# Windowed correlation attention followed by top-4 routed gated experts, in chunks

A Trainium2 kernel in raw Bass, and a series of changes to it. Each change is traced through the code, then its result is given.

Each engine runs its own program, and in the main loop they all walk the same Python list `steps` once per chunk of 512 tokens. The tensor engine transposes and scores head groups, mixes values and runs the expert matmuls; the scalar engine does the table functions and several PSUM copies; the vector engine builds operands and combines banks; GpSimd masks the damping tiles and applies the gates. The eight PSUM banks `H1`, `H3`, `Y`, `S0`, `S1`, `U`, `TA` and `TB` are reused throughout, `TB` by several kinds of step in turn. Ordering comes from `Count` semaphores: each starts with `per` increments, and `after(c, k)` is `c * per + (per + k + 1)`, so a negative `k` names work of the chunk before.

## The inputs

The reference program's inputs, by name, type and shape:

~~~text
L0_attn_x: float32 [8, 256, 128]
L0_attn_Wg: float32 [128, 128]
L0_attn_bg: float32 [128]
L0_attn_Wv: float32 [128, 128]
L0_attn_bv: float32 [128]
L0_attn_Wo: float32 [128, 128]
L0_attn_bo: float32 [128]
L0_ffn_Wg: float32 [128, 32]
L0_ffn_W1: float32 [32, 128, 64]
L0_ffn_W2: float32 [32, 64, 128]
L0_ffn_W3: float32 [32, 128, 64]
L0_ffn_Ws1: float32 [128, 128]
L0_ffn_Ws2: float32 [128, 128]
L0_ffn_Ws3: float32 [128, 128]
~~~

## The kernel

This version passes the check below. Parts that the changes do not touch are left out, as marked.

~~~python
import numpy as np
import concourse.bass as bass
from concourse import mybir
from contextlib import ExitStack
P = 128
def windowed_attention_and_routed_experts(nc, tokens_in, project_in, bias_in, out_bias_in, attn_out_in,
                                          up_in, down_in, tokens_out):
    f32, f32r = mybir.dt.float32, mybir.dt.float32r
    ALU = mybir.AluOpType
    ACT = mybir.ActivationFunctionType
    AX = mybir.AxisListType
    TILES = tokens_in.shape[1]
    D = tokens_in.shape[2]
    HEADS, HD = 16, 8
    SEQ_TILES = 2
    BANDS = SEQ_TILES + 1
    EXPERTS = 32
    TOP = 4
    PAIRS = up_in.shape[1]
    CHUNK_TILES = 4
    CHUNK = CHUNK_TILES * P
    CHUNKS = TILES // CHUNK_TILES
    SEQS = CHUNK_TILES // SEQ_TILES
    QUAD = 4
    GROUPS = SEQS * HEADS // QUAD
    CHUNK_HEADS = GROUPS * QUAD
    GPS = GROUPS // SEQS
    SLOTS = 32
    TERMS = 3 * HD
    CAPACITY = 4 * (TILES * P * TOP) // EXPERTS
    SEQ = SEQ_TILES * P
    LN_EPS, CORR_EPS = 1e-5, 1e-8
    G_RING, L_RING, T_RING, ACT_RING = 4, 2, 4, 3
    PROJ = project_in.shape[1]
    ctx = ExitStack()
    with ctx:
        def sb(name, shape, dt=f32):
            return ctx.enter_context(nc.sbuf_tensor(name, shape, dt))
        def pb(name):
            return ctx.enter_context(nc.psum_tensor(name, [P, 512], f32))
        def sem(name):
            return ctx.enter_context(nc.semaphore(name))
        class Count:
            def __init__(self, name, per):
                self.sem, self.per = sem(name), per
            def after(self, c, k):
                return c * self.per + (self.per + k + 1)
        x = sb("x", [P, TILES, D])
# ... lines 49 to 54 left out
        UP_PIECES = 1 if PAIRS < 4 else 4
        up_bounds = [PAIRS * i // UP_PIECES for i in range(UP_PIECES + 1)]
        STAGE = max(b - a for a, b in zip(up_bounds, up_bounds[1:]))
# ... lines 58 to 64 left out
        values = sb("values", [P, TILES, D])
        g_hi = sb("g_hi", [P, TILES, D], f32r)
        g_lo = sb("g_lo", [P, TILES, D])
        half_log = sb("half_log", [P, TILES, HEADS])
        gates = sb("gates", [P, TILES, EXPERTS])
        ident = sb("ident", [P, P])
        ones = sb("ones", [P, P])
        causal = sb("causal", [P, P])
        behind = sb("behind", [P, P])
        y_sb = sb("y_sb", [P, CHUNK])
        turned = y_sb
        turned_log = sb("turned_log", [P, 2 * P])
        pairs_tm = sb("pairs_tm", [P, 2, SEQ_TILES, HEADS, SLOTS])
        v32 = [sb(f"v32_{s}", [P, SEQ_TILES, HEADS, SLOTS]) for s in range(SEQS)]
        key_log = [sb(f"key_log{s}", [P, SEQ_TILES, HEADS]) for s in range(SEQS)]
        def room(buf, at, rows, cols):
            flat = buf[:, :, :].rearrange("p a b -> p (a b)")
            return flat[:, at * CHUNK:at * CHUNK + rows * cols].rearrange("p (a b) -> p a b", b=cols)
        pairs_T = [sb(f"pairs_T{i}", [P, 2, SEQ], f32r) for i in range(2)]
        row_log = [sb(f"row_log{i}", [P, SEQ_TILES, QUAD, P]) for i in range(L_RING)]
        damp = [sb(f"damp{i}", [P, BANDS, P]) for i in range(T_RING)]
        corr = [sb(f"corr{i}", [P, QUAD, BANDS * P]) for i in range(2)]
        corr2 = [sb("corr2_0", [P, QUAD, BANDS * P]), room(genes, 0, QUAD, BANDS * P)]
        mixed = room(xn, 0, 2, SEQ_TILES * P)
        sums = [sb(f"sums{s}", [P, 2, SEQ_TILES, HEADS, HD + 1]) for s in range(SEQS)]
# ... lines 90 to 126 left out
        f_flat = corr2[1][:, :, :].rearrange("p a b -> p (a b)")
        fresh_row = f_flat[:, 0:512].rearrange("p (t e) -> p t e", e=EXPERTS)
        fresh_expert = f_flat[:, 512:1024].rearrange("p (e t) -> p e t", t=TILES)
        H1, H3, Y, S0, S1, U, TA, TB = (pb(n) for n in ("H1", "H3", "Y", "S0", "S1", "U", "TA", "TB"))
        S = [S0, S1]
        gates_dram = nc.dram_tensor("gates_dram", (EXPERTS, TILES * P), f32, kind="Internal").ap()
        logs_dram = nc.dram_tensor("logs_dram", (TILES, HEADS, P), f32, kind="Internal").ap()
        steps = []
        def add(kind, k, n):
            if 0 <= k < n:
                steps.append((kind, k))
        HALF = CHUNK_HEADS // 2
        LAST = HALF + 6
        DENSE = 11
        pair_at = [[] for _ in range(LAST)]
        for p in range(1, PAIRS):
            pair_at[min(p * HALF // DENSE if p < DENSE else HALF + (p - DENSE), LAST - 1)].append(p)
        add("up", 0, PAIRS)
        add("build", 0, SEQS)
        add("pair_turn", 0, GROUPS)
        add("damp", 0, CHUNK_HEADS)
        add("damp", 1, CHUNK_HEADS)
        for t in range(LAST):
            for p in pair_at[t]:
                add("up", p, PAIRS)
                add("gate", p - 1, PAIRS)
            for s in range(SEQS):
                if t == (s + 1) * GPS * 2 + 2:
                    add("weigh", s, SEQS)
            if t % 2 == 0:
                add("pair_turn", t // 2 + 1, GROUPS)
            else:
                add("mix_turn", (t - 3) // 2, GROUPS)
            add("score", 2 * t, CHUNK_HEADS)
            add("damp", 2 * t + 2, CHUNK_HEADS)
# ... lines 162 to 219 left out
        NORM_STEPS = 8
# ... lines 221 to 225 left out
        def last_use(k, ring, per):
            return next(j for j in range(k - 1, k - 1 - per, -1) if (j % per) % ring == k % ring)
        def tb(kind, k):
            return tb_uses.index((kind, k))
        block = ctx.enter_context(nc.Block())
        @block.sync
        def _(sp):
# ... lines 233 to 257 left out
            with sp.Fori(0, CHUNKS) as c:
                for kind, k in steps:
                    if kind == "damp" and k % QUAD == 0:
# ... lines 261 to 265 left out
                        sp.dma_start(row_log[g % L_RING][:, :, :, :],
                                     src.partition_broadcast(P)).then_inc(log_ld[g % L_RING], 16)
                    if kind == "up" and k >= 1:
                        slot = (k - 1) % G_RING
                        sp.wait_ge(gated_done.sem, gated_done.after(c, k - 1 - G_RING))
                        for half in range(2):
                            row = gates_dram[2 * (k - 1) + half, bass.ds(c * CHUNK, CHUNK)]
                            sp.dma_start(gate_row[slot][half * 64:(half + 1) * 64, :],
                                         row.partition_broadcast(64)).then_inc(gate_ld[slot], 16)
                sp.wait_ge(summed.sem, summed.after(c, 0))
                sp.dma_start(tokens_out[:, bass.ds(c * CHUNK_TILES, CHUNK_TILES), :],
                             x[:, bass.ds(c * CHUNK_TILES, CHUNK_TILES), :]).then_inc(stored, 16)
            sp.wait_ge(stored, 16 * CHUNKS)
        @block.gpsimd
        def _(pool):
            n = [0]
            def chain(ins):
                n[0] += 1
                ins.then_inc(filled, 1)
                pool.wait_ge(filled, n[0])
            chain(nc.gpsimd.memset(ident[:, :], 0.0))
            nc.gpsimd.affine_select(out=ident[:, :], in_=ident[:, :], compare_op=ALU.not_equal, fill=1.0, base=0,
# ... lines 288 to 291 left out
            nc.gpsimd.affine_select(out=behind[:, :], in_=ones[:, :], compare_op=ALU.is_ge, fill=0.0, base=0,
                                    pattern=[[-1, P]], channel_multiplier=1).then_inc(made, 1)
            nc.gpsimd.memset(pairs_tm[:, :, :, :, :], 0.0).then_inc(filled, 1)
            n[0] += 1
            for s in range(SEQS):
                nc.gpsimd.memset(v32[s][:, :, :, :], 0.0).then_inc(filled, 1)
                n[0] += 1
            pool.wait_ge(filled, n[0])
            for s in range(SEQS):
                ins = nc.gpsimd.memset(v32[s][:, :, :, HD:HD + 1], 1.0)
                n[0] += 1
                ins.then_inc(filled, 1)
            for i in range(UP_PIECES):
                a, b = up_bounds[i], up_bounds[i + 1]
                pool.wait_ge(up_hi_done, i + 1)
                nc.gpsimd.tensor_tensor(up_lo[:, a:b, :, :], up_stage[:, i % 2, 0:b - a, :, :],
                                        up_hi[:, a:b, :, :].bitcast(f32), ALU.subtract).then_inc(up_lo_done, 1)
            pool.wait_ge(filled, n[0])
            pool.sem_inc(zeroed, 1)
            for count in (windowed, gated_done):
                pool.sem_inc(count.sem, count.per)
            pool.wait_ge(filled, n[0])
            outside = pool.to_reg(-1.0)
            def go():
                pool.sem_inc(let_on, 1)
            with pool.Fori(0, CHUNKS) as c:
                for kind, k in steps:
                    if kind == "damp":
                        pool.wait_ge(damped.sem, damped.after(c, k))
                        go()
                        t = damp[k % T_RING]
                        nc.gpsimd.affine_select(out=t[:, 0:3:2, :], in_=t[:, 0:3:2, :], compare_op=ALU.is_ge,
                                                fill=outside, base=0, pattern=[[0, 2], [1, P]], channel_multiplier=-1)
                        nc.gpsimd.affine_select(out=t[:, 1, :], in_=t[:, 1, :], compare_op=ALU.is_ge,
                                                fill=outside, base=0, pattern=[[-1, P]],
                                                channel_multiplier=1).then_inc(windowed.sem, 1)
                    if kind == "gate" and k >= 1:
                        slot = (k - 1) % G_RING
                        uses = (PAIRS - 1) // G_RING
                        pool.wait_ge(glu_done.sem, glu_done.after(c, k))
                        pool.wait_ge(gate_ld[slot], c * (32 * uses) + 32 * ((k - 1) // G_RING + 1))
                        pool.wait_ge(down_done.sem, down_done.after(c, last_use(k, ACT_RING, PAIRS)))
                        nc.gpsimd.tensor_tensor(hidden[k % ACT_RING][:, :], glu[k % 2][:, :],
                                                gate_row[slot][:, :], ALU.mult).then_inc(gated_done.sem, 1)
        @block.scalar
        def _(act):
            act.wait_ge(var_ready, 1)
            nc.scalar.activation(std[:, :], var_eps[:, :], ACT.Sqrt).then_inc(std_ready, 1)
            for q in range(CHUNKS):
                act.wait_ge(xT_turned, q + 1)
                nc.scalar.activation(xT[:, q * CHUNK:(q + 1) * CHUNK], S[q % 2][:, :], ACT.Copy).then_inc(xT_kept, 1)
            for q in range(2):
                act.wait_ge(genes_kept, (q + 1) * TILES // 2)
                r = slice(q * TILES // 2, (q + 1) * TILES // 2)
                nc.scalar.activation(squares[:, r, :], genes[:, r, :], ACT.Square).then_inc(squared, 1)
            act.wait_ge(norm2_ready, 1)
            nc.scalar.activation(norm[:, :, :], norm2[:, :, :], ACT.Sqrt).then_inc(norm_ready, 1)
            act.wait_ge(clamped, 1)
            nc.scalar.activation(log_norm[:, :, :], norm[:, :, :], ACT.Ln, scale=CORR_EPS ** -0.5).then_inc(logged, 1)
            act.wait_ge(shifted, 1)
            nc.scalar.activation(prob, logits[:, :, :], ACT.Exp).then_inc(prob_ready, 1)
            for i in range(UP_PIECES):
                a, b = up_bounds[i], up_bounds[i + 1]
                act.wait_ge(up_ld[i % 2], 16 * (i // 2 + 1))
                nc.scalar.activation(up_hi[:, a:b, :, :], up_stage[:, i % 2, 0:b - a, :, :],
                                     ACT.Copy).then_inc(up_hi_done, 1)
            act.wait_ge(logs_turned, 1)
            nc.scalar.activation(turned_log[:, :], TB[:, 0:2 * P], ACT.Copy).then_inc(logs_kept, 1)
            act.wait_ge(gates_turned, 1)
            nc.scalar.activation(turned[:, :], TA[:, :], ACT.Copy).then_inc(gates_kept, 1)
            for count in (damped, squared2, pair_kept, mix_kept, silu_done, y_kept):
                act.sem_inc(count.sem, count.per)
            with act.Fori(0, CHUNKS) as c:
                def keep_pairs(g):
                    act.wait_ge(pair_turned.sem, pair_turned.after(c, g))
                    act.wait_ge(scored.sem, scored.after(c, QUAD * (g - 2) + QUAD - 1))
                    nc.scalar.activation(pairs_T[g % 2][:, :, :], TA[:, :].rearrange("p (w q) -> p w q", w=2),
                                         ACT.Copy).then_inc(pair_kept.sem, 1)
                def square(k):
                    g, h = k // QUAD, k % QUAD
                    act.wait_ge(correlated.sem, correlated.after(c, k))
                    act.wait_ge(mix_done.sem, mix_done.after(c, g - 2))
                    nc.scalar.activation(corr2[g % 2][:, h, :], corr[g % 2][:, h, :], ACT.Square,
                                         scale=0.5).then_inc(squared2.sem, 1)
                for kind, k in steps:
                    if kind == "pair_turn":
                        keep_pairs(k)
                    if kind == "damp":
                        g, h = k // QUAD, k % QUAD
                        s = g // GPS
                        if h == 0:
                            act.wait_ge(log_ld[g % L_RING], c * (16 * GROUPS // L_RING) + 16 * (g // L_RING + 1))
                            act.wait_ge(built.sem, built.after(c, s))
                        act.wait_ge(correlated.sem, correlated.after(c, k - T_RING))
                        head = (g % GPS) * QUAD + h
                        rows = row_log[g % L_RING]
                        nc.scalar.activation(damp[k % T_RING][:, 0:2, :], rows[:, :, h, :], ACT.Tanh,
                                             bias=key_log[s][:, 0, head:head + 1])
                        nc.scalar.activation(damp[k % T_RING][:, 2, :], rows[:, 1, h, :], ACT.Tanh,
                                             bias=key_log[s][:, 1, head:head + 1]).then_inc(damped.sem, 1)
                    if kind == "score" and k >= 1:
                        square(k - 1)
                    if kind == "score" and k == CHUNK_HEADS - 1:
                        square(k)
                    if kind == "mix":
                        act.wait_ge(mix_done.sem, mix_done.after(c, k))
                        act.wait_ge(tb_written.sem, tb_written.after(
                            c, tb("mix_turn", k - 1) if k else tb("mix_turn", GROUPS - 1) - len(tb_uses)))
                        nc.scalar.activation(mixed[:, :, :].rearrange("p a b -> p (a b)"), U[:, :],
                                             ACT.Copy).then_inc(mix_kept.sem, 1)
                    if kind == "plain":
                        act.wait_ge(tb_written.sem, tb_written.after(c, tb("plain", k)))
                        act.wait_ge(norm_step.sem, norm_step.after(c, NORM_STEPS * (k + 1) - 1 - NORM_STEPS * SEQS))
                        nc.scalar.activation(plain[k][:, :, :, :].rearrange("p a b c -> p (a b c)"),
                                             TB[:, 0:SEQ_TILES * HEADS * (HD + 1)],
                                             ACT.Copy).then_inc(tb_read.sem, 1)
                    if kind == "up":
                        act.wait_ge(up1_done.sem, up1_done.after(c, k))
                        act.wait_ge(glu_done.sem, glu_done.after(c, last_use(k, 2, PAIRS)))
                        nc.scalar.activation(silu[k % 2][:, :], H1[:, :], ACT.Silu).then_inc(silu_done.sem, 1)
                    if kind == "attend":
                        act.wait_ge(tb_written.sem, tb_written.after(c, tb("attend", k)))
                        nc.scalar.activation(attended_T[:, :], TB[:, 0:SEQ], ACT.Copy).then_inc(tb_read.sem, 1)
                    if kind == "finish":
                        act.wait_ge(down_done.sem, down_done.after(c, PAIRS - 1))
                        act.wait_ge(tb_written.sem, tb_written.after(c, tb("finish", 0) - len(tb_uses)))
                        nc.scalar.activation(y_sb[:, :], Y[:, :], ACT.Copy).then_inc(y_kept.sem, 1)
        @block.vector
        def _(dve):
            n = [0]
            def chain(ins):
                n[0] += 1
                ins.then_inc(v_step, 1)
                dve.wait_ge(v_step, n[0])
# ... lines 426 to 515 left out
            dve.wait_ge(prob_ready, 1)
            chain(nc.vector.tensor_reduce(per_tile[0][:, :], prob, AX.X, ALU.add))
            chain(nc.vector.reciprocal(per_tile[2][:, :], per_tile[0][:, :]))
            share_b = per_tile[2][:, :].unsqueeze(2).to_broadcast([P, TILES, EXPERTS])
            chain(nc.vector.tensor_tensor(above, prob, share_b, ALU.mult))
            nc.vector.tensor_tensor(gates[:, :, :], above, place, ALU.mult).then_inc(gates_ready, 1)
            for q in range(CHUNKS):
                cols = slice(q * CHUNK, (q + 1) * CHUNK)
                dve.wait_ge(xT_kept, q + 1)
                last = nc.vector.tensor_copy(x_hi[:, cols], xT[:, cols])
            chain(last)
            nc.vector.tensor_tensor(x_lo[:, :], xT[:, :], x_hi[:, :].bitcast(f32), ALU.subtract).then_inc(x_split, 1)
            for count in (built, correlated, glu_done, tb_read, fitted, attended_ready, norm_step, summed):
                dve.sem_inc(count.sem, count.per)
            dve.wait_ge(genes_ready, 1)
            dve.wait_ge(half_ready, 1)
            dve.wait_ge(zeroed, 1)
            with dve.Fori(0, CHUNKS) as c:
                for kind, k in steps:
                    if kind == "build":
                        s = k
                        rows = bass.ds(c * CHUNK_TILES + s * SEQ_TILES, SEQ_TILES)
                        dve.wait_ge(pair_turned.sem, pair_turned.after(c, s * GPS - 1))
                        dve.wait_ge(mix_done.sem, mix_done.after(c, (s + 1) * GPS - 1 - GROUPS))
                        dve.wait_ge(damped.sem, damped.after(c, (s + 1) * GPS * QUAD - 1 - CHUNK_HEADS))
                        def heads(buf):
                            return buf.rearrange("p t (h d) -> p (t h) d", d=HD)
                        def part(which, at):
                            return pairs_tm[:, which].rearrange("p t h w -> p (t h) w")[:, :, at * HD:(at + 1) * HD]
                        def twice(which, step):
                            both = pairs_tm[:, which].rearrange("p t h (j d) -> p (t h) j d", d=HD)
                            return both[:, :, 0:step + 1:step, :]
                        hi, lo = heads(g_hi[:, rows, :].bitcast(f32)), heads(g_lo[:, rows, :])
                        hi2 = hi.unsqueeze(2).to_broadcast([P, SEQ_TILES * HEADS, 2, HD])
                        for dst, src in ((twice(0, 2), hi2), (part(0, 1), lo), (twice(1, 1), hi2), (part(1, 2), lo),
                                         (v32[s][:, :, :, 0:HD].rearrange("p t h w -> p (t h) w"),
                                          heads(values[:, rows, :]))):
                            nc.vector.tensor_copy(dst, src)
                        nc.vector.tensor_copy(key_log[s][:, :, :], half_log[:, rows, :]).then_inc(built.sem, 1)
                    if kind == "score":
                        g, h = k // QUAD, k % QUAD
                        dve.wait_ge(scored.sem, scored.after(c, k))
                        dve.wait_ge(windowed.sem, windowed.after(c, k))
                        dve.wait_ge(mix_done.sem, mix_done.after(c, g - 2))
                        nc.vector.scalar_tensor_tensor(
                            out=corr[g % 2][:, h, :], in0=damp[k % T_RING][:, :, :].rearrange("p a b -> p (a b)"),
                            scalar=1.0, in1=S[k % 2][:, 0:BANDS * P], op0=ALU.add,
                            op1=ALU.mult).then_inc(correlated.sem, 1)
                    if kind == "mix_turn":
                        dve.wait_ge(tb_written.sem, tb_written.after(c, tb("mix_turn", k)))
                        s, q = k // GPS, k % GPS
                        src = TB[:, :].rearrange("p (a h w) -> p a h w", h=QUAD, w=SLOTS)[:, :, :, 0:HD + 1]
                        dst = sums[s][:, :, :, q * QUAD:(q + 1) * QUAD, :].rearrange("p a b h w -> p (a b) h w")
                        nc.vector.tensor_copy(dst, src).then_inc(tb_read.sem, 1)
                    if kind == "up":
                        dve.wait_ge(up3_done.sem, up3_done.after(c, k))
                        dve.wait_ge(silu_done.sem, silu_done.after(c, k))
                        if k == 0:
                            dve.wait_ge(down_done.sem, down_done.after(c, last_use(k, ACT_RING, PAIRS)))
                            dst = hidden[0]
                        else:
                            dve.wait_ge(gated_done.sem, gated_done.after(c, k - 3))
                            dst = glu[k % 2]
                        nc.vector.tensor_tensor(dst[:, :], silu[k % 2][:, :], H3[:, :],
                                                ALU.mult).then_inc(glu_done.sem, 1)
                    first = NORM_STEPS * k
                    def own(j):
                        dve.wait_ge(norm_step.sem, norm_step.after(c, first + j))
                    if kind == "fit":
                        dve.wait_ge(tb_read.sem, tb_read.after(c, tb("mix_turn", (k + 1) * GPS - 1)))
                        nc.vector.tensor_scalar(mean_d[:, :, :], sums[k][:, 0, :, :, HD], 1.0 / (4 * SEQ), 1.0,
                                                ALU.mult, ALU.add).then_inc(norm_step.sem, 1)
                        own(0)
                        nc.vector.reciprocal(inv[:, :, :], mean_d[:, :, :]).then_inc(fitted.sem, 1)
                    if kind == "weigh":
                        dve.wait_ge(tb_written.sem, tb_written.after(c, tb("fit", k)))
                        nc.vector.reciprocal(total[:, :], TB[:, 0:HEADS]).then_inc(tb_read.sem, 1)
                        dve.wait_ge(tb_read.sem, tb_read.after(c, tb("fit", k)))
                        dve.wait_ge(fitted.sem, fitted.after(c, k))
                        nc.vector.scalar_tensor_tensor(
                            out=alpha[:, :, :], in0=inv[:, :, :], scalar=0.25,
                            in1=total[:, :].unsqueeze(1).to_broadcast([P, SEQ_TILES, HEADS]),
                            op0=ALU.mult, op1=ALU.mult).then_inc(norm_step.sem, 1)
                        own(1)
                        M = SEQ_TILES * HEADS
                        a_b = alpha[:, :, :].rearrange("p t h -> p (t h)").unsqueeze(2).to_broadcast([P, M, HD + 1])
                        def rows(buf):
                            return buf.rearrange("p t h w -> p (t h) w")
                        first_sum, second_sum = rows(sums[k][:, 0]), rows(sums[k][:, 1])
                        nc.vector.scalar_tensor_tensor(out=rows(num[:, :, :, :]), in0=second_sum, scalar=2.0, in1=a_b,
                                                       op0=ALU.mult, op1=ALU.mult).then_inc(norm_step.sem, 1)
                        own(2)
                        nc.vector.tensor_tensor(rows(num2[:, :, :, :]), rows(num[:, :, :, :]), first_sum,
                                                ALU.add).then_inc(norm_step.sem, 1)
                        own(3)
                        nc.vector.tensor_tensor(rows(num[:, :, :, :]), rows(num2[:, :, :, :]), a_b,
# ... lines 612 to 642 left out
        def _(pe):
# ... lines 644 to 682 left out
            with pe.Fori(0, CHUNKS) as c:
                def take_tb(kind, k):
                    pe.wait_ge(tb_read.sem, tb_read.after(c, tb(kind, k) - 1))
                xs_hi, xs_lo = x_hi[:, bass.ds(c * CHUNK, CHUNK)], x_lo[:, bass.ds(c * CHUNK, CHUNK)]
                for kind, k in steps:
# ... lines 688 to 707 left out
                    if kind == "mix":
                        s, q = k // GPS, k % GPS
                        pe.wait_ge(mix_kept.sem, mix_kept.after(c, k - 1))
                        for power, src in enumerate((corr[k % 2], corr2[k % 2])):
                            if power == 0:
                                pe.wait_ge(correlated.sem, correlated.after(c, QUAD * k + QUAD - 1))
                            else:
                                pe.wait_ge(squared2.sem, squared2.after(c, QUAD * k + QUAD - 1))
                            for t in range(SEQ_TILES):
                                for h in range(QUAD):
                                    cols = slice(power * SEQ + t * P, power * SEQ + SEQ)
                                    rhs = src[:, h, 0:SEQ] if t == 0 else src[:, h, SEQ:SEQ + P]
                                    last = nc.tensor.matmul(U[h * SLOTS:(h + 1) * SLOTS, cols],
                                                            v32[s][:, t, q * QUAD + h, :], rhs,
                                                            start=(t == 0), stop=(t == 1), skip_group_check=True)
                        last.then_inc(mix_done.sem, 1)
                    if kind == "mix_turn":
                        pe.wait_ge(mix_kept.sem, mix_kept.after(c, k))
                        take_tb(kind, k)
                        for power in range(2):
                            for t in range(SEQ_TILES):
                                at = (power * SEQ_TILES + t) * P
                                last = nc.tensor.transpose(TB[:, at:at + P], mixed[:, power, t * P:(t + 1) * P], ident[:, :])
                        last.then_inc(tb_written.sem, 1)
                    if kind == "plain":
                        take_tb(kind, k)
                        W = HEADS * (HD + 1)
# ... lines 735 to 739 left out
                        nc.tensor.matmul(TB[:, W:2 * W], causal[:, :], v9[1], start=False, stop=True,
                                         skip_group_check=True).then_inc(tb_written.sem, 1)
                    if kind == "fit":
                        pe.wait_ge(fitted.sem, fitted.after(c, k))
                        take_tb(kind, k)
                        nc.tensor.matmul(TB[:, 0:HEADS], ones[:, :], inv[:, 0, :], start=True, stop=False)
                        nc.tensor.matmul(TB[:, 0:HEADS], ones[:, :], inv[:, 1, :], start=False,
                                         stop=True).then_inc(tb_written.sem, 1)
                    if kind == "attend":
                        pe.wait_ge(attended_ready.sem, attended_ready.after(c, k))
                        take_tb(kind, k)
                        for t in range(SEQ_TILES):
                            last = nc.tensor.transpose(TB[:, t * P:(t + 1) * P], attended[:, t, :], ident[:, :])
                        last.then_inc(tb_written.sem, 1)
                    if kind == "add_attended":
                        pe.wait_ge(tb_read.sem, tb_read.after(c, tb("attend", k)))
                        take_tb(kind, k)
                        for t in range(SEQ_TILES):
                            last = nc.tensor.matmul(TB[:, t * D:(t + 1) * D], attended_T[:, t * P:(t + 1) * P],
                                                    wo[:, :], start=True, stop=True, skip_group_check=True)
                        last.then_inc(tb_written.sem, 1)
                    if kind == "up":
                        pe.wait_ge(silu_done.sem, silu_done.after(c, k - 1))
                        for which, (bank, done) in enumerate(((H1, up1_done), (H3, up3_done))):
                            if which == 1:
                                pe.wait_ge(glu_done.sem, glu_done.after(c, k - 1))
                            nc.tensor.matmul(bank[:, :], up_hi[:, k, which, :], xs_hi, start=True, stop=False)
                            nc.tensor.matmul(bank[:, :], up_hi[:, k, which, :], xs_lo, start=False, stop=False)
                            nc.tensor.matmul(bank[:, :], up_lo[:, k, which, :], xs_hi, start=False,
                                             stop=True).then_inc(done.sem, 1)
                    if kind == "down":
                        if k == 0:
                            pe.wait_ge(glu_done.sem, glu_done.after(c, 0))
                            pe.wait_ge(y_kept.sem, y_kept.after(c, -1))
                        else:
                            pe.wait_ge(gated_done.sem, gated_done.after(c, k - 1))
                        nc.tensor.matmul(Y[:, :], down_w[:, k, :], hidden[k % ACT_RING][:, :], start=(k == 0),
                                         stop=(k == PAIRS - 1)).then_inc(down_done.sem, 1)
                    if kind == "finish":
                        pe.wait_ge(y_kept.sem, y_kept.after(c, 0))
                        take_tb(kind, k)
                        for t in range(CHUNK_TILES):
                            last = nc.tensor.transpose(TB[:, t * P:(t + 1) * P], y_sb[:, t * P:(t + 1) * P],
                                                       ident[:, :])
                        last.then_inc(tb_written.sem, 1)
def kernel(L0_attn_x, L0_attn_Wg, L0_attn_bg, L0_attn_Wv, L0_attn_bv, L0_attn_Wo, L0_attn_bo, L0_ffn_Wg,
           L0_ffn_W1, L0_ffn_W2, L0_ffn_W3, L0_ffn_Ws1, L0_ffn_Ws2, L0_ffn_Ws3):
    import concourse.bacc as bacc
    from concourse.bass_utils import run_bass_kernel_spmd
    B, T, D = L0_attn_x.shape
    E, _, H = L0_ffn_W1.shape
    def tiles(a):
        return a.reshape(B * T // P, P, D).transpose(1, 0, 2)
    def up_pairs(shared, experts):
        return np.concatenate([shared[:, None, :], experts.transpose(1, 0, 2).reshape(D, E // 2, 2 * H)], axis=1)
    arrays = {
# ... lines 796 to 806 left out
    args = [nc.dram_tensor(k, a.shape, mybir.dt.from_np(a.dtype), kind="ExternalInput").ap()
            for k, a in arrays.items()]
    args.append(nc.dram_tensor("tokens_out", (P, B * T // P, D), mybir.dt.float32, kind="ExternalOutput").ap())
# ... lines 810 to 813 left out
~~~

## The check

Each version is built for the chip and then run in the instruction-level simulator with its race detector on. The run must end, and the outputs must be finite and agree with the reference within bounds. A version can fail by a data race (a PSUM bank conflict among them), a semaphore race, a deadlock, NaN or inf, wrong values, a read of memory that it has not written, or a refusal by the build. The simulator fills memory that was never written with NaN and refuses most reads of bytes that still belong to an earlier tile.

## Change 1, to the kernel above

~~~diff
--- before.py
+++ after.py
@@ -306,11 +306,11 @@
                 pool.wait_ge(up_hi_done, i + 1)
                 nc.gpsimd.tensor_tensor(up_lo[:, a:b, :, :], up_stage[:, i % 2, 0:b - a, :, :],
                                         up_hi[:, a:b, :, :].bitcast(f32), ALU.subtract).then_inc(up_lo_done, 1)
-            pool.wait_ge(filled, n[0])
-            pool.sem_inc(zeroed, 1)
-            for count in (windowed, gated_done):
+            for count in (built, windowed, gated_done):
                 pool.sem_inc(count.sem, count.per)
             pool.wait_ge(filled, n[0])
+            pool.wait_ge(genes_ready, 1)
+            pool.wait_ge(half_ready, 1)
             outside = pool.to_reg(-1.0)
             def go():
                 pool.sem_inc(let_on, 1)
~~~

This change drops the GpSimd increment of `zeroed` and one wait on `filled`, adds `built` to the counts that engine pre-increments, and makes it wait for `genes_ready` and `half_ready`. Two things are to be checked: whether every wait on `zeroed` is still met by an increment, and whether `built` receives its starting `count.per` exactly once across all engines.

`dve.wait_ge(zeroed, 1)` is the last wait ahead of `with dve.Fori(0, CHUNKS) as c:`, and the diff deletes `pool.sem_inc(zeroed, 1)`, the increment it counts on. The vector engine stops there, so the `build` branch with its copy into `key_log[s]` is not entered. Its `sem_inc` calls for `built`, `correlated` and the rest stand ahead of that wait and still run.

`built` gains one per `build` step, two per chunk, so `per` is 2. The vector engine adds 2 and GpSimd now adds 2 more: the count starts at 4. At `damp` 0 the scalar engine waits for `built.after(0, 0)`, which is 0 + 2 + 0 + 1 = 3, and passes with no build done. Its wait on `correlated` for index -4 asks for 29 of the 32 already given.

The `ACT.Tanh` then takes `bias=key_log[s][:, 0, head:head + 1]` with `s` = 0 from a buffer not yet written. The missing `zeroed` would show as a deadlock only once every engine had stopped, and the scalar engine reaches this read before that: `pair_turn` 0, ahead of it in `steps`, works on the `pairs_tm` that GpSimd has set to 0.0.

Verdict: it reads memory that it has not written, or goes out of bounds.

Result: the version read memory that it had not written, or went out of bounds.

~~~text
RuntimeError: Attempt to read data for sbuf tensor key_log0 (id: 34) accessed memory that's uninitialized
~~~

## Change 2, to the kernel above

~~~diff
--- before.py
+++ after.py
@@ -74,7 +74,7 @@
         y_sb = sb("y_sb", [P, CHUNK])
         turned = y_sb
         turned_log = sb("turned_log", [P, 2 * P])
-        pairs_tm = sb("pairs_tm", [P, 2, SEQ_TILES, HEADS, SLOTS])
+        pairs_tm = sb("pairs_tm", [P, SEQ_TILES, 2, HEADS, SLOTS])
         v32 = [sb(f"v32_{s}", [P, SEQ_TILES, HEADS, SLOTS]) for s in range(SEQS)]
         key_log = [sb(f"key_log{s}", [P, SEQ_TILES, HEADS]) for s in range(SEQS)]
         def room(buf, at, rows, cols):
@@ -141,8 +141,8 @@
         pair_at = [[] for _ in range(LAST)]
         for p in range(1, PAIRS):
             pair_at[min(p * HALF // DENSE if p < DENSE else HALF + (p - DENSE), LAST - 1)].append(p)
+        add("build", 0, SEQS)
         add("up", 0, PAIRS)
-        add("build", 0, SEQS)
         add("pair_turn", 0, GROUPS)
         add("damp", 0, CHUNK_HEADS)
         add("damp", 1, CHUNK_HEADS)
@@ -359,14 +359,9 @@
             nc.scalar.activation(turned_log[:, :], TB[:, 0:2 * P], ACT.Copy).then_inc(logs_kept, 1)
             act.wait_ge(gates_turned, 1)
             nc.scalar.activation(turned[:, :], TA[:, :], ACT.Copy).then_inc(gates_kept, 1)
-            for count in (damped, squared2, pair_kept, mix_kept, silu_done, y_kept):
+            for count in (damped, squared2, silu_done, y_kept):
                 act.sem_inc(count.sem, count.per)
             with act.Fori(0, CHUNKS) as c:
-                def keep_pairs(g):
-                    act.wait_ge(pair_turned.sem, pair_turned.after(c, g))
-                    act.wait_ge(scored.sem, scored.after(c, QUAD * (g - 2) + QUAD - 1))
-                    nc.scalar.activation(pairs_T[g % 2][:, :, :], TA[:, :].rearrange("p (w q) -> p w q", w=2),
-                                         ACT.Copy).then_inc(pair_kept.sem, 1)
                 def square(k):
                     g, h = k // QUAD, k % QUAD
                     act.wait_ge(correlated.sem, correlated.after(c, k))
@@ -374,8 +369,6 @@
                     nc.scalar.activation(corr2[g % 2][:, h, :], corr[g % 2][:, h, :], ACT.Square,
                                          scale=0.5).then_inc(squared2.sem, 1)
                 for kind, k in steps:
-                    if kind == "pair_turn":
-                        keep_pairs(k)
                     if kind == "damp":
                         g, h = k // QUAD, k % QUAD
                         s = g // GPS
@@ -393,12 +386,6 @@
                         square(k - 1)
                     if kind == "score" and k == CHUNK_HEADS - 1:
                         square(k)
-                    if kind == "mix":
-                        act.wait_ge(mix_done.sem, mix_done.after(c, k))
-                        act.wait_ge(tb_written.sem, tb_written.after(
-                            c, tb("mix_turn", k - 1) if k else tb("mix_turn", GROUPS - 1) - len(tb_uses)))
-                        nc.scalar.activation(mixed[:, :, :].rearrange("p a b -> p (a b)"), U[:, :],
-                                             ACT.Copy).then_inc(mix_kept.sem, 1)
                     if kind == "plain":
                         act.wait_ge(tb_written.sem, tb_written.after(c, tb("plain", k)))
                         act.wait_ge(norm_step.sem, norm_step.after(c, NORM_STEPS * (k + 1) - 1 - NORM_STEPS * SEQS))
@@ -525,7 +512,7 @@
                 last = nc.vector.tensor_copy(x_hi[:, cols], xT[:, cols])
             chain(last)
             nc.vector.tensor_tensor(x_lo[:, :], xT[:, :], x_hi[:, :].bitcast(f32), ALU.subtract).then_inc(x_split, 1)
-            for count in (built, correlated, glu_done, tb_read, fitted, attended_ready, norm_step, summed):
+            for count in (built, pair_kept, mix_kept, correlated, glu_done, tb_read, fitted, attended_ready, norm_step, summed):
                 dve.sem_inc(count.sem, count.per)
             dve.wait_ge(genes_ready, 1)
             dve.wait_ge(half_ready, 1)
@@ -561,6 +548,16 @@
                             out=corr[g % 2][:, h, :], in0=damp[k % T_RING][:, :, :].rearrange("p a b -> p (a b)"),
                             scalar=1.0, in1=S[k % 2][:, 0:BANDS * P], op0=ALU.add,
                             op1=ALU.mult).then_inc(correlated.sem, 1)
+                    if kind == "pair_turn":
+                        dve.wait_ge(pair_turned.sem, pair_turned.after(c, k))
+                        dve.wait_ge(scored.sem, scored.after(c, QUAD * (k - 2) + QUAD - 1))
+                        nc.vector.tensor_copy(pairs_T[k % 2][:, :, :],
+                                              TA[:, :].rearrange("p (w q) -> p w q", w=2)).then_inc(pair_kept.sem, 1)
+                    if kind == "mix":
+                        dve.wait_ge(mix_done.sem, mix_done.after(c, k))
+                        dve.wait_ge(tb_written.sem, tb_written.after(
+                            c, tb("mix_turn", k - 1) if k else tb("mix_turn", GROUPS - 1) - len(tb_uses)))
+                        nc.vector.tensor_copy(mixed.rearrange("p a b -> p (a b)"), U[:, :]).then_inc(mix_kept.sem, 1)
                     if kind == "mix_turn":
                         dve.wait_ge(tb_written.sem, tb_written.after(c, tb("mix_turn", k)))
                         s, q = k // GPS, k % GPS
~~~

This change declares `pairs_tm` with `SEQ_TILES` before the pair axis, puts `build` ahead of `up`, and moves the copies into `pairs_T` and `mixed` from the scalar to the vector engine. Two things are to be checked: whether writers and readers of `pairs_tm` address the same elements under the new shape, and whether the vector engine's moved waits depend only on work that can finish before them.

`SEQ_TILES` is 2 and the pair axis is 2, so both orders declare [128, 2, 2, 16, 32] with the same strides. `part`, `twice` and any other index on `pairs_tm` give writers and readers the addresses they had.

`build` 0, now first, asks only for counts of the chunk before: `pair_turned` -1, `mix_done` -5, `damped` -17. `pair_kept` and `mix_kept` still get `per` once and one increment per copy. At `pair_turn` k ≥ 1 (t = 2k - 2) the vector engine waits for that step's `pair_turned` and for `scored` 4k - 5. The next step added is `score` 4k - 4, where it already waited on tensor work queued behind both.

At `mix` k the tensor engine needs `squared2` 4k + 3, issued at `score` 4k + 4, or at `score` 31 for the last group. Previously the scalar engine itself waited for `mix_done` at `mix` k, so those squares stand ahead of it in `steps`. `mix_turn` k - 1, at t = 2k + 1, precedes that `score` too. The moved waits name only work already queued.

Verdict: it passes the check.

Result: the version passed the check.

## Change 3, to the kernel above

~~~diff
--- before.py
+++ after.py
@@ -316,6 +316,23 @@
                 pool.sem_inc(let_on, 1)
             with pool.Fori(0, CHUNKS) as c:
                 for kind, k in steps:
+                    if kind == "build":
+                        s = k
+                        rows = bass.ds(c * CHUNK_TILES + s * SEQ_TILES, SEQ_TILES)
+                        pool.wait_ge(pair_turned.sem, pair_turned.after(c, s * GPS - 1))
+                        pool.wait_ge(mix_done.sem, mix_done.after(c, (s + 1) * GPS - 1 - GROUPS))
+                        pool.wait_ge(damped.sem, damped.after(c, (s + 1) * GPS * QUAD - 1 - CHUNK_HEADS))
+                        go()
+                        def part(which, at):
+                            return pairs_tm[:, :, which, :, at * HD:(at + 1) * HD]
+                        hi = g_hi[:, rows, :].bitcast(f32).rearrange("p t (h d) -> p t h d", d=HD)
+                        lo = g_lo[:, rows, :].rearrange("p t (h d) -> p t h d", d=HD)
+                        vals = values[:, rows, :].rearrange("p t (h d) -> p t h d", d=HD)
+                        for dst, src in ((part(0, 0), hi), (part(0, 1), lo), (part(0, 2), hi),
+                                         (part(1, 0), hi), (part(1, 1), hi), (part(1, 2), lo),
+                                         (v32[s][:, :, :, 0:HD], vals)):
+                            nc.gpsimd.tensor_copy(dst, src)
+                        nc.gpsimd.tensor_copy(key_log[s][:, :, :], half_log[:, rows, :]).then_inc(built.sem, 1)
                     if kind == "damp":
                         pool.wait_ge(damped.sem, damped.after(c, k))
                         go()
~~~

This change adds a `build` branch to the GpSimd loop that fills `pairs_tm`, `v32` and `key_log`, calls `go()` and increments `built`. Two things are to be checked: whether each `build` step has one writer of those buffers and one increment of `built` across the engines, and whether `part` indexes by `which` the axis of `pairs_tm` that its readers take for it.

The vector engine keeps its own `build` branch, so `pairs_tm`, `v32[s]` and `key_log[s]` have two writers per step and `built` two increments, while `built.after(0, 0)` is still 2 + 0 + 1 = 3 on a start of 2. GpSimd has no `up` branch and goes straight to `build` 0. The vector engine meets `up` 0 first and waits there on `up3_done` and `silu_done`.

GpSimd's one increment can therefore announce build 0 while the vector copies are still to come, and the `pair_turn` 0 transposes may read `pairs_tm`. The vector engine's first copy, into `twice(0, 2)`, has only `pair_turned.after(0, -1)` to hold it against those reads, and that is `per`, a count from before this chunk's first transpose. Its write and the tensor engine's read are unordered: a data race.

The new `part` puts `which` on axis 2, while `pairs_tm[:, which]` has it on axis 1. Both axes hold 2, so the shapes agree, but (which 1, tile 0) lands in (which 0, tile 1). That fault spoils values only; the race strikes in the first build, before outputs are compared.

Verdict: it fails with a data race.

Result: the version failed with a data race.

~~~text
RaceCondition: Single-core race (core 0)
WRITE(pairs_tm) without proper synchronization with prior op READ(pairs_tm) which is PE instruction #47, but this WRITE is only synchronized with PE instructions through #46.
Prior Instruction I-2219 :  PE Matmult wait:S[pair_kept]>=R[PE_tmp_2216] out=[dt.float32@TA_set:[[512, 128], [1, 128]]] in=[dt.float32@ident_set:[[128, 128], [1, 128]], dt.float32@pairs_tm_set:[[2048, 128], [1, 128]]] start_tensor_calc=True stop_tensor_calc=True is_transpose=True tile_size=(128, 128) tile_position=(0, 0) 
Current Instruction I-1606 : DVE TensorCopy out=[dt.float32@pairs_tm_set:[[2048, 128], [16, 64], [1, 8]]] in=[dt.float32@g_hi_set:R[DVE_tmp_1613][[2048, 128], [8, 32], [0, 2], [1, 8]]] 
~~~
